# A change to a kernel

A Trainium2 kernel in Tile for eight cores. Each change is traced through the code before it is run; then its result is given, and at the end why.

## The inputs

From the reference program:

~~~python
kernel_name = 'mk_flamingo_gated_d1_seqx_r8_5860fe'
~~~

The reference program's inputs, by name, type and shape, before any split over the cores:

~~~text
x: bfloat16 [64, 64, 128]
ctx_1024: bfloat16 [64, 64, 128]
g_xattn: bfloat16 [1]
g_ffn: bfloat16 [1]
L0_xattn_ln1_g: bfloat16 [128]
L0_xattn_ln1_b: bfloat16 [128]
L0_xattn_ln2_g: bfloat16 [128]
L0_xattn_ln2_b: bfloat16 [128]
L0_xattn_Wq: bfloat16 [128, 128]
L0_xattn_Wk: bfloat16 [128, 128]
L0_xattn_Wv: bfloat16 [128, 128]
L0_xattn_Wfc: bfloat16 [128, 128]
L0_ffn_Wg: bfloat16 [128, 8]
L0_ffn_Ws1: bfloat16 [128, 256]
L0_ffn_Ws3: bfloat16 [128, 256]
L0_ffn_Ws2: bfloat16 [256, 128]
L0_ffn_We1: bfloat16 [8, 128, 256]
L0_ffn_We3: bfloat16 [8, 128, 256]
L0_ffn_We2: bfloat16 [8, 256, 128]
~~~

## The kernel

This version passes the check below.

~~~python
import numpy as np
import concourse.bass as bass
from concourse import mybir
F32 = mybir.dt.float32
BF = mybir.dt.bfloat16
HF = mybir.dt.float16
ACT = mybir.ActivationFunctionType
ALU = mybir.AluOpType
AX = mybir.AxisListType
EPS = 1e-5
SCALE = 8 ** -0.5
def input_shard_spec():
    core = ("core_a", "core_b", "hbm")
    return {"x": (core, None, None), "ctx_1024": (core, None, None)}
def kernel(tc, ins, outs):
    nc = tc.nc
    out = outs[0]
    groups = [list(range(8))]
    pid = nc.sync.partition_id()
    with (
        tc.sbuf_pool(name="const", bufs=1) as cp,
        tc.psum_pool(name="ps", bufs=1) as pp,
    ):
        def ps(shape, dt, tag, bufs):
            return pp.tile(shape, dt, name=tag, tag=tag, bufs=bufs)
        tiles = {}
        def sb(shape, dt, name, h=None):
            if (name, h) not in tiles:
                tiles[name, h] = cp.tile(shape, dt, name=name if h is None else "%s_%d" % (name, h))
            return tiles[name, h]
        pB = lambda shape, dt=F32: ps(shape, dt, "b", 7)
        x = sb([128, 4, 128], BF, "x")
        c = sb([128, 4, 128], BF, "c")
        ident = sb([128, 128], HF, "ident")
        ident_dram = nc.inline_tensor(np.eye(128, dtype=np.float16))
        msk_np = np.zeros((128, 2), np.float32)
        for p in range(128):
            msk_np[p, (p // 8) % 2] = 1.0
        msk = sb([128, 2], F32, "msk")
        msk_dram = nc.inline_tensor(msk_np)
        prm = sb([128, 4], BF, "prm")
        prmf = sb([128, 4], F32, "prmf")
        gts = sb([128, 2], BF, "gts")
        wq = sb([128, 128], BF, "wq")
        wqm = sb([128, 544], BF, "wqm")
        wk = sb([128, 128], BF, "wk")
        wv = sb([128, 128], BF, "wv")
        wfc = sb([128, 128], BF, "wfc")
        wfm = sb([128, 2, 128], BF, "wfm")
        wg = sb([128, 8], BF, "wg")
        w1 = sb([128, 9, 256], BF, "w1")
        w3 = sb([128, 9, 256], BF, "w3")
        w2 = sb([128, 9, 2, 128], BF, "w2")
        vbd = sb([128, 4, 8, 2, 17], HF, "vbd")
        neghalf = sb([128, 2], F32, "neghalf")
        ones = sb([128, 1], BF, "ones")
        base = sb([128, 1], F32, "base")
        flag = sb([1, 1], F32, "flag")
        eps = sb([128, 2], F32, "eps")
        dum = sb([128, 512], BF, "dum")
        tg = sb([128, 2], F32, "tg")
        tg3 = sb([128, 1], F32, "tg3")
        def load():
            lnp = [ins["L0_xattn_" + k][:].unsqueeze(1) for k in ("ln1_g", "ln1_b", "ln2_g", "ln2_b")]
            for q in (0, 2):
                for dst, key in ((c, "ctx_1024"), (x, "x")):
                    nc.sync.dma_start(out=dst[:, q:q + 2], in_=ins[key][:, :, :].flatten().rearrange("(t p d) -> p t d", t=4, p=128)[:, q:q + 2])
            nc.scalar.preload_act_table_set("natural_log_exp_and_others")
            nc.sync.dma_start(out=ident[:], in_=ident_dram[:, :])
            nc.sync.dma_start(out=wq[:], in_=ins["L0_xattn_Wq"][:, :])
            for i, k in enumerate(("g_xattn", "g_ffn")):
                nc.gpsimd.dma_start(out=gts[:, i:i + 1], in_=ins[k][:].unsqueeze(0).to_broadcast([128, 1]))
            for i in (2, 3):
                nc.gpsimd.dma_start(out=prm[:, i:i + 1], in_=lnp[i])
            for i in (0, 1):
                nc.sync.dma_start(out=prm[:, i:i + 1], in_=lnp[i])
            nc.sync.dma_start(out=wk[:], in_=ins["L0_xattn_Wk"][:, :])
            nc.sync.dma_start(out=wv[:], in_=ins["L0_xattn_Wv"][:, :])
            nc.sync.dma_start(out=msk[:], in_=msk_dram[:, :])
            nc.sync.dma_start(out=wfc[:], in_=ins["L0_xattn_Wfc"][:, :])
            nc.sync.dma_start(out=w1[:, 8], in_=ins["L0_ffn_Ws1"][:, :])
            nc.sync.dma_start(out=w3[:, 8], in_=ins["L0_ffn_Ws3"][:, :])
            nc.sync.dma_start(out=wg[:], in_=ins["L0_ffn_Wg"][:, :])
            nc.sync.dma_start(out=w2[:, 8], in_=ins["L0_ffn_Ws2"].rearrange("(p c) d -> p c d", c=2))
            for e0 in (0, 2, 4, 6):
                nc.sync.dma_start(out=w1[:, e0:e0 + 2], in_=ins["L0_ffn_We1"][e0:e0 + 2].rearrange("e d f -> d e f"))
                nc.sync.dma_start(out=w3[:, e0:e0 + 2], in_=ins["L0_ffn_We3"][e0:e0 + 2].rearrange("e d f -> d e f"))
                nc.sync.dma_start(out=w2[:, e0:e0 + 2], in_=ins["L0_ffn_We2"][e0:e0 + 2].rearrange("e (p c) d -> p e c d", c=2))
            nc.vector.memset(dum[:], 0.0)
            nc.vector.memset(wqm[:], 0.0)
            nc.vector.memset(vbd[:], 0.0)
            nc.gpsimd.memset(vbd[0:64, :, :, 0, 16:17], 1.0)
            nc.gpsimd.memset(vbd[64:128, :, :, 1, 16:17], 1.0)
            nc.gpsimd.memset(neghalf[:], -0.5)
            nc.gpsimd.memset(ones[:], 1.0)
            nc.gpsimd.memset(base[:], float(np.exp(SCALE)))
            nc.gpsimd.memset(eps[:, 0:1], EPS)
            nc.gpsimd.memset(eps[:, 1:2], EPS * EPS)
        def weights0a():
            nc.gpsimd.tensor_copy(out=wqm[:].rearrange("p (j r) -> p j r", j=4)[:, :, 0:128].rearrange("p j (g e) -> p j g e", g=4)[:, :, :, 0:8],
                                  in_=wq[:].rearrange("p (g j e) -> p j g e", g=4, j=4))
        def weights0b():
            nc.gpsimd.tensor_copy(out=prmf[:, 0:2], in_=prm[:, 0:2])
            nc.gpsimd.tensor_copy(out=prmf[:, 2:4], in_=prm[:, 2:4])
        def weights1():
            for i in range(2):
                nc.gpsimd.tensor_scalar(out=wfm[:, i], in0=wfc[:], scalar1=msk[:, i:i + 1], scalar2=None, op0=ALU.mult)
        def gates0():
            nc.scalar.activation(out=tg[:], in_=gts[:], func=ACT.Exp, scale=2.0)
        def gates1():
            nc.gpsimd.tensor_scalar(out=tg[:], in0=tg[:], scalar1=1.0, scalar2=None, op0=ALU.add)
        def gates2():
            nc.vector.reciprocal(out=tg[:], in_=tg[:])
        def gates3():
            nc.gpsimd.tensor_scalar(out=tg[:], in0=tg[:], scalar1=-2.0, scalar2=1.0, op0=ALU.mult, op1=ALU.add)
            nc.gpsimd.tensor_scalar(out=tg3[:], in0=tg[:, 1:2], scalar1=1.0 / 3.0, scalar2=None, op0=ALU.mult)
        hot = [None]
        redo = [False]
        coll = [None]
        def fill(n, cols=512):
            if redo[0]:
                return
            if hot[0] is None:
                hot[0] = ps([128, 512], F32, "acc", 1)
            for _ in range(n):
                nc.tensor.matmul(hot[0][:, 0:cols], dum[:, 0:128], dum[:, 0:cols], start=True, stop=True, skip_group_check=True)
        S = [dict() for _ in range(4)]
        shared = {}
        rec_all = sb([128, 4, 8, 2], F32, "rec")
        chk = {}
        def check0():
            r = rec_all[:].rearrange("p a b c -> p (a b c)")
            a, b = sb([128, 64], BF, "ck_a"), sb([128, 64], BF, "ck_b")
            nc.gpsimd.tensor_scalar(out=a[:], in0=r, scalar1=1e-30, scalar2=None, op0=ALU.is_ge)
            nc.gpsimd.tensor_scalar(out=b[:], in0=r, scalar1=1e25, scalar2=None, op0=ALU.is_le)
            nc.gpsimd.tensor_tensor(out=a[:], in0=a[:], in1=b[:], op=ALU.mult)
        def check1():
            chk["ps"] = pB([1, 64])
            nc.tensor.matmul(chk["ps"][:], ones[:], sb([128, 64], BF, "ck_a")[:], start=True, stop=True)
        def check2():
            nc.vector.tensor_reduce(out=flag[:], in_=chk["ps"][:], axis=AX.X, op=ALU.min)
        def ln_stats(h):
            mv, st = sb([128, 2, 2], F32, "mv", h), sb([128, 2, 6], F32, "st", h)
            for k in range(2):
                nc.vector.bn_stats(out=st[:, k], in_=(c, x)[k][:, h])
            for k in range(2):
                nc.vector.bn_aggr(out=mv[:, k], in_=st[:, k])
        def ln_rstd(h):
            mv, rs = sb([128, 2, 2], F32, "mv", h), sb([128, 2], F32, "rs", h)
            nc.scalar.activation(out=rs[:, 0:1], in_=mv[:, 0, 1:2], func=ACT.Ln, bias=eps[:, 0:1])
            nc.scalar.activation(out=rs[:, 1:2], in_=mv[:, 1, 1:2], func=ACT.Ln, scale=1.0 + EPS, bias=eps[:, 1:2])
            nc.scalar.activation(out=rs[:], in_=rs[:], func=ACT.Exp, scale=-0.5)
        def ln_z(h, k, eng):
            z, mv, rs = sb([128, 2, 128], HF, "z", h), sb([128, 2, 2], F32, "mv", h), sb([128, 2], F32, "rs", h)
            (nc.gpsimd if eng == "pool" else nc.vector).tensor_scalar(out=z[:, k], in0=(c, x)[k][:, h], scalar1=mv[:, k, 0:1], scalar2=rs[:, k:k + 1],
                                                                      op0=ALU.subtract, op1=ALU.mult)
        def ln_tr(h):
            S[h]["zT"] = pB([128, 2, 128], HF)
            for k in range(2):
                nc.tensor.transpose(S[h]["zT"][:, k], sb([128, 2, 128], HF, "z", h)[:, k], ident[:])
        def ln_out(h, k, eng):
            dst = S[h]["sT" if k == 0 else "tT"] = sb([128, 128], HF, "sT" if k == 0 else "tT", h)
            g_, b_ = prmf[:, 2 * k:2 * k + 1], prmf[:, 2 * k + 1:2 * k + 2]
            if eng == "act":
                nc.scalar.activation(out=dst[:], in_=S[h]["zT"][:, k], func=ACT.Identity, scale=g_, bias=b_)
            else:
                nc.vector.tensor_scalar(out=dst[:], in0=S[h]["zT"][:, k], scalar1=g_, scalar2=b_, op0=ALU.mult, op1=ALU.add)
        def copy(eng):
            return nc.scalar.copy if eng == "act" else nc.vector.tensor_copy
        def kv_mm(h):
            S[h]["kv"] = pB([128, 2, 128])
            nc.tensor.matmul(S[h]["kv"][:, 0], wk[:], S[h]["sT"][:], start=True, stop=True)
            nc.tensor.matmul(S[h]["kv"][:, 1], S[h]["sT"][:], wv[:], start=True, stop=True)
        def k_ev(h, eng):
            S[h]["kT"] = sb([128, 2, 64], HF, "kT", h)
            copy(eng)(out=S[h]["kT"][:].rearrange("d b q -> d (b q)"), in_=S[h]["kv"][:, 0])
        def q_mm(h):
            S[h]["qps"] = pB([128, 4, 128])
            S[h]["qm"] = sb([128, 4, 2, 64], HF, "qm", h)
            for j in range(4):
                nc.tensor.matmul(S[h]["qps"][:, j], wqm[:, 128 * j:128 * j + 128], S[h]["tT"][:], start=True, stop=True)
        def q_ev(h, jj, eng):
            copy(eng)(out=S[h]["qm"][:, 2 * jj:2 * jj + 2].rearrange("d j b q -> d j (b q)"), in_=S[h]["qps"][:, 2 * jj:2 * jj + 2])
        def v_ev(h, eng):
            for bp in range(2):
                r = slice(64 * bp, 64 * bp + 64)
                ov_, iv = vbd[r, h, :, bp, 0:16], S[h]["kv"][r, 1].rearrange("k (h w) -> k h w", h=8)
                if eng == "act":
                    nc.scalar.activation(out=ov_, in_=iv, func=ACT.Identity, scale=tg[r, 0:1])
                else:
                    nc.vector.tensor_scalar(out=ov_, in0=iv, scalar1=tg[r, 0:1], scalar2=None, op0=ALU.mult)
        def scores(h):
            s = S[h]
            if h % 2 == 0:
                shared["sps"] = [pB([128, 2, 256]) for _ in range(4)]
            s["sps"] = [t[:, h % 2] for t in shared["sps"]]
            s["E"] = sb([128, 4, 4, 64], BF, "E", h)
            for g in range(4):
                for bp in range(2):
                    nc.tensor.matmul(s["sps"][g][64 * bp:64 * bp + 64], s["kT"][32 * g:32 * g + 32, bp],
                                     s["qm"][32 * g:32 * g + 32, :, bp], start=True, stop=True)
        def exps(h, g):
            nc.scalar.activation(out=S[h]["E"][:, g].rearrange("k j q -> k (j q)"), in_=S[h]["sps"][g], func=ACT.Exp, scale=SCALE)
        def av(h):
            s = S[h]
            s["O"] = pB([128, 8, 2, 17])
            for hp in range(8):
                g, jj = hp // 2, 2 * (hp % 2)
                nc.tensor.matmul(s["O"][:, hp], s["E"][:, g, jj:jj + 2].rearrange("k j q -> k (j q)"),
                                 vbd[:, h, hp].rearrange("k b w -> k (b w)"), start=True, stop=True)
        def norm(h):
            O, On = S[h]["O"], sb([128, 2, 8, 16], HF, "On", h)
            nc.vector.reciprocal(out=rec_all[:, h], in_=O[:, :, :, 16])
            nc.vector.tensor_tensor(out=On[:].rearrange("k b h w -> k h b w"), in0=O[:, :, :, 0:16],
                                    in1=rec_all[:, h].unsqueeze(3).to_broadcast([128, 8, 2, 16]), op=ALU.mult)
        def o_tr(h):
            S[h]["OTp"] = pB([128, 2, 128], HF)
            for bp in range(2):
                nc.tensor.transpose(S[h]["OTp"][:, bp], sb([128, 2, 8, 16], HF, "On", h)[:, bp].rearrange("k h w -> k (h w)"), ident[:])
        def o_ev(h, eng):
            OT = sb([128, 2, 2, 64], HF, "OT", h)
            copy(eng)(out=OT[:].rearrange("d i b q -> d b i q"), in_=S[h]["OTp"][:].rearrange("d b (i q) -> d b i q", i=2))
        def proj(h):
            y = S[h]["y"] = pB([128, 128])
            OT = sb([128, 2, 2, 64], HF, "OT", h)
            nc.tensor.matmul(y[:], ident[:], x[:, h], start=True, stop=False)
            for i in range(2):
                nc.tensor.matmul(y[:], OT[:, i].rearrange("d b q -> d (b q)"), wfm[:, i], start=False, stop=(i == 1))
        def x1_copy(h, eng):
            copy(eng)(out=sb([128, 128], F32, "x1", h)[:], in_=S[h]["y"][:])
        def ln2_stats(h):
            mv, st = sb([128, 2], F32, "mv2", h), sb([128, 6], F32, "st2", h)
            nc.vector.bn_stats(out=st[:], in_=S[h]["y"][:])
            nc.vector.bn_aggr(out=mv[:], in_=st[:])
        def ln2_rstd(h, eng):
            mv, rs = sb([128, 2], F32, "mv2", h), sb([128, 1], F32, "rs2", h)
            if eng == "act" and not redo[0]:
                nc.scalar.activation(out=rs[:], in_=mv[:, 1:2], func=ACT.Ln, bias=eps[:, 0:1])
                nc.scalar.activation(out=rs[:], in_=rs[:], func=ACT.Exp, scale=-0.5)
            else:
                nc.gpsimd.tensor_scalar(out=rs[:], in0=mv[:, 1:2], scalar1=EPS, scalar2=None, op0=ALU.add)
                nc.gpsimd.tensor_tensor(out=rs[:], in0=rs[:], in1=neghalf[:, 0:1], op=ALU.pow)
        def ln2_z(h, eng):
            (nc.gpsimd if eng == "pool" else nc.vector).tensor_scalar(
                out=sb([128, 128], HF, "z2", h)[:], in0=sb([128, 128], F32, "x1", h)[:], scalar1=sb([128, 2], F32, "mv2", h)[:, 0:1],
                scalar2=sb([128, 1], F32, "rs2", h)[:], op0=ALU.subtract, op1=ALU.mult)
        def ln2_tr(h):
            S[h]["zTp"] = pB([128, 128], HF)
            nc.tensor.transpose(S[h]["zTp"][:], sb([128, 128], HF, "z2", h)[:], ident[:])
        def ln2_ev(h, eng):
            S[h]["z2T"] = sb([128, 128], HF, "z2T", h)
            copy(eng)(out=S[h]["z2T"][:], in_=S[h]["zTp"][:])
        def logits(h):
            S[h]["lg"] = pB([128, 8])
            nc.tensor.matmul(S[h]["lg"][:], S[h]["z2T"][:], wg[:], start=True, stop=True)
        def gate0(h):
            nc.vector.tensor_scalar(out=sb([128, 8], F32, "lc", h)[:], in0=S[h]["lg"][:], scalar1=1e-30, scalar2=16.64, op0=ALU.add, op1=ALU.min)
        def gate1(h):
            lc, mx, rp = sb([128, 8], F32, "lc", h), sb([128, 8], F32, "mx", h), sb([128, 8], F32, "rp", h)
            nc.vector.max(out=mx[:], in_=lc[:])
            nc.vector.memset(mx[:, 2:8], 3e38)
            rl = sb([128, 8], F32, "rl", h)
            nc.vector.reciprocal(out=rl[:], in_=lc[:])
            nc.vector.match_replace(out=rp[:], in_to_replace=mx[:], in_values=lc[:], imm_value=1e30)
            nc.vector.scalar_tensor_tensor(out=sb([128, 8], F32, "ml", h)[:], in0=rp[:], scalar=1e29, in1=rl[:], op0=ALU.is_ge, op1=ALU.mult)
        def gate_sig(h):
            nc.scalar.activation(out=sb([128, 8], F32, "sg", h)[:], in_=sb([128, 8], F32, "lc", h)[:], func=ACT.Silu)
        def gate2(h):
            gm, den = sb([128, 8], F32, "gm", h), sb([128, 1], F32, "den", h)
            nc.vector.tensor_tensor(out=gm[:], in0=sb([128, 8], F32, "ml", h)[:], in1=sb([128, 8], F32, "sg", h)[:], op=ALU.mult)
            nc.vector.tensor_reduce(out=den[:], in_=gm[:], axis=AX.X, op=ALU.add)
            nc.vector.reciprocal(out=den[:], in_=den[:])
            nc.vector.tensor_scalar(out=sb([128, 8], HF, "w", h)[:], in0=gm[:], scalar1=den[:], scalar2=None, op0=ALU.mult)
        def wb_mm(h, k):
            wb = S[h]["wb%d" % k] = pB([128, 4, 128])
            for ee in range(4):
                nc.tensor.matmul(wb[:, ee], sb([128, 8], HF, "w", h)[:, 4 * k + ee:4 * k + ee + 1].to_broadcast([128, 128]), ident[:], start=True, stop=True)
        def wb_ev(h, k):
            nc.scalar.copy(out=sb([128, 4, 128], HF, "wbs%d" % k, h)[:], in_=S[h]["wb%d" % k][:])
        def xw_mul(h, k, eng):
            zb = S[h]["z2T"][:].unsqueeze(1).to_broadcast([128, 4, 128])
            w_ = S[h]["wb%d" % k] if eng == "psum" else sb([128, 4, 128], HF, "wbs%d" % k, h)
            (nc.gpsimd if eng == "pool" else nc.vector).tensor_tensor(out=sb([128, 8, 128], HF, "xw", h)[:, 4 * k:4 * k + 4], in0=zb, in1=w_[:], op=ALU.mult)
        def f_shared(h):
            t = S[h]["h1_0"] = pB([128, 2, 2, 128])
            for i, w_ in ((0, w1), (1, w3)):
                for f in range(2):
                    nc.tensor.matmul(t[:, i, f], w_[:, 8, f::2], S[h]["z2T"][:], start=True, stop=True)
        def f_h1(h, m):
            t = S[h]["h1_%d" % m] = pB([128, 2, 2, 128])
            for ee in range(2):
                for f in range(2):
                    nc.tensor.matmul(t[:, ee, f], w1[:, 2 * m - 2 + ee, f::2], S[h]["z2T"][:], start=True, stop=True)
        def f_silu(h, m):
            t = S[h]["h1_%d" % m]
            if m == 0:
                nc.scalar.activation(out=sb([128, 2, 128], BF, "sl0", h)[:], in_=t[:, 0], func=ACT.Silu)
            else:
                nc.scalar.activation(out=sb([128, 2, 2, 128], BF, "sl%d" % m, h)[:], in_=t[:], func=ACT.Silu)
        def f_h3(h, m):
            t = S[h]["h3_%d" % m] = pB([128, 2, 2, 128])
            for ee in range(2):
                for f in range(2):
                    e = 2 * m - 2 + ee
                    nc.tensor.matmul(t[:, ee, f], w3[:, e, f::2], sb([128, 8, 128], HF, "xw", h)[:, e], start=True, stop=True)
        def f_ev3(h, m):
            nc.scalar.copy(out=sb([128, 2, 2, 128], BF, "e3%d" % m, h)[:], in_=S[h]["h3_%d" % m][:])
        def f_mul(h, m, eng):
            if m == 0:
                nc.vector.tensor_tensor(out=sb([128, 2, 128], BF, "hh0", h)[:], in0=sb([128, 2, 128], BF, "sl0", h)[:], in1=S[h]["h1_0"][:, 1], op=ALU.mult)
                return
            in1 = S[h]["h3_%d" % m] if eng == "psum" else sb([128, 2, 2, 128], BF, "e3%d" % m, h)
            flat = lambda t: t[:].rearrange("p e f q -> p (e f q)")
            (nc.gpsimd if eng == "pool" else nc.vector).tensor_tensor(out=flat(sb([128, 2, 2, 128], BF, "hh%d" % m, h)), in0=flat(sb([128, 2, 2, 128], BF, "sl%d" % m, h)),
                                                                      in1=flat(in1), op=ALU.mult)
        def f_w2(h, m):
            if "acc" not in shared:
                shared["acc"] = ps([128, 2, 128], F32, "acc", 1)
            a = shared["acc"][:, h % 2]
            if m == 0:
                hh = sb([128, 2, 128], BF, "hh0", h)
                for f in range(2):
                    nc.tensor.matmul(a, hh[:, f], w2[:, 8, f], start=(f == 0), stop=(f == 1), skip_group_check=True)
                return
            hh = sb([128, 2, 2, 128], BF, "hh%d" % m, h)
            for ee in range(2):
                for f in range(2):
                    nc.tensor.matmul(a, hh[:, ee, f], w2[:, 2 * m - 2 + ee, f], start=False, stop=(f == 1), skip_group_check=True)
        def slow_scores(h):
            s = S[h]
            for hg in range(2):
                sp = pB([128, 8, 64])
                for hd in range(8):
                    g, j = (8 * hg + hd) // 4, hd % 4
                    for bp in range(2):
                        nc.tensor.matmul(sp[64 * bp:64 * bp + 64, hd], s["qm"][32 * g:32 * g + 32, j, bp], s["kT"][32 * g:32 * g + 32, bp], start=True, stop=True)
                top = sb([128, 8, 1], F32, "slow_top")
                nc.vector.tensor_reduce(out=top[:, :, 0], in_=sp[:], axis=AX.X, op=ALU.max)
                dif = sb([128, 8, 64], F32, "slow_dif")
                nc.vector.tensor_tensor(out=dif[:], in0=sp[:], in1=top[:].to_broadcast([128, 8, 64]), op=ALU.subtract)
                pw = sb([128, 8, 64], HF, "slow_pw")
                nc.gpsimd.tensor_tensor(out=pw[:].rearrange("p a b -> p (a b)"), in0=base[:].to_broadcast([128, 512]),
                                        in1=dif[:].rearrange("p a b -> p (a b)"), op=ALU.pow)
                pt = pB([128, 2, 4, 64], HF)
                for hd in range(8):
                    for bp in range(2):
                        r = slice(64 * bp, 64 * bp + 64)
                        nc.tensor.transpose(pt[r, hd // 4, hd % 4], pw[r, hd], ident[r, r])
                nc.vector.tensor_copy(out=s["E"][:, 2 * hg:2 * hg + 2], in_=pt[:])
        every = [nc.dram_tensor("every%d" % h, [8, 128, 128], BF) for h in range(4)]
        flags = sb([1, 8, 1], F32, "flags")
        good = sb([1, 1], mybir.dt.int32, "good")
        ov = out[:, :, :].flatten().rearrange("(r t c x) -> t c r x", r=8, t=4, c=16)
        def mine(h):
            nc.vector.scalar_tensor_tensor(out=sb([128, 128], BF, "mine", h)[:], in0=shared["acc"][:, h % 2], scalar=tg3[:, 0:1],
                                           in1=sb([128, 128], F32, "x1", h)[:], op0=ALU.mult, op1=ALU.add)
        def send(h, one=None):
            cc, i = coll[0], h if one is None else one
            inc = cc.remote_dma_broadcast_einops(every[h][:, :, :], sb([128, 128], BF, "mine", h)[:], remote_sem=cc.sems[i], repeat="R p f -> S R p f")
            if one is None:
                cc.wait_inc(cc.sems[h], inc, acquire=[every[h][:, :, :]])
            elif h == 3:
                cc.wait_inc(cc.sems[i], 4 * inc, acquire=[e[:, :, :] for e in every])
        def store(h, eng=nc.sync):
            eng.dma_start(out=ov[h], in_=every[h][:, :, :].flatten().rearrange("(r c x) -> c r x", r=8, c=16))
        def sendflag():
            cc = coll[0]
            inc = cc.remote_dma_broadcast_einops(flags[:], flag[:], remote_sem=cc.sems[4], repeat="R p f -> S p R f")
            cc.wait_inc(cc.sems[4], inc, acquire=[flags[:]])
        def allflags():
            nc.vector.tensor_reduce(out=good[:], in_=flags[:].rearrange("p r f -> p (r f)"), axis=AX.X, op=ALU.min)
        def preload():
            nc.scalar.preload_act_table_set("silu_and_others")
        order = [
            (ln_stats, 0), (ln_stats, 1), (ln_rstd, 0), (ln_stats, 3), (ln_rstd, 1), (weights0a,), (ln_z, 0, 1, 'pool'), (ln_z, 0, 0, 'dve'), (gates0,),
            (ln_stats, 2), (ln_rstd, 3), (gates1,), (ln_tr, 0), (fill, 3), (ln_z, 1, 0, 'dve'), (ln_rstd, 2), (ln_z, 3, 1, 'pool'), (ln_z, 3, 0, 'dve'),
            (gates2,), (ln_z, 1, 1, 'dve'), (ln_tr, 1), (ln_z, 2, 1, 'dve'), (weights0b,), (ln_tr, 3), (fill, 1), (ln_z, 2, 0, 'pool'),
            (ln_out, 0, 0, 'dve'), (ln_out, 1, 1, 'dve'), (ln_out, 0, 1, 'act'), (kv_mm, 0), (ln_out, 1, 0, 'dve'), (gates3,), (q_mm, 1),
            (k_ev, 0, 'act'), (ln_out, 3, 1, 'dve'), (q_mm, 0), (weights1,), (ln_out, 3, 0, 'dve'), (q_ev, 1, 1, 'act'), (kv_mm, 1), (v_ev, 0, 'dve'),
            (q_mm, 3), (q_ev, 0, 1, 'act'), (kv_mm, 3), (q_ev, 0, 0, 'act'), (ln_tr, 2), (fill, 3), (v_ev, 1, 'dve'), (q_ev, 1, 0, 'act'),
            (ln_out, 2, 1, 'act'), (q_ev, 3, 1, 'dve'), (k_ev, 1, 'act'), (q_ev, 3, 0, 'dve'), (q_mm, 2), (ln_out, 2, 0, 'dve'), (scores, 0),
            (q_ev, 2, 0, 'act'), (v_ev, 3, 'dve'), (scores, 1), (kv_mm, 2), (fill, 5), (exps, 0, 3), (k_ev, 3, 'dve'), (q_ev, 2, 1, 'dve'),
            (exps, 0, 0), (exps, 1, 2), (exps, 0, 1), (exps, 0, 2), (exps, 1, 1), (av, 0), (fill, 1), (exps, 1, 3), (exps, 1, 0), (norm, 0),
            (k_ev, 2, 'act'), (av, 1), (v_ev, 2, 'act'), (scores, 2), (scores, 3), (norm, 1), (o_tr, 0), (fill, 1), (exps, 2, 2), (exps, 3, 2),
            (o_tr, 1), (fill, 1), (o_ev, 0, 'act'), (o_ev, 1, 'dve'), (exps, 3, 3), (proj, 0), (exps, 2, 1), (proj, 1), (fill, 2), (exps, 2, 3),
            (ln2_stats, 0), (x1_copy, 1, 'act'), (exps, 2, 0), (x1_copy, 0, 'dve'), (ln2_stats, 1), (exps, 3, 0), (av, 2), (exps, 3, 1),
            (ln2_rstd, 1, 'pool'), (ln2_rstd, 0, 'act'), (norm, 2), (av, 3), (fill, 1), (preload,), (norm, 3), (ln2_z, 0, 'pool'), (o_tr, 2), (fill, 1),
            (ln2_z, 1, 'dve'), (o_tr, 3), (check0,), (ln2_tr, 0), (ln2_tr, 1), (fill, 1), (o_ev, 2, 'act'), (o_ev, 3, 'dve'), (ln2_ev, 0, 'act'),
            (proj, 3), (ln2_ev, 1, 'act'), (proj, 2), (logits, 0), (ln2_stats, 3), (f_h1, 0, 3), (f_h1, 0, 2), (ln2_stats, 2), (f_silu, 0, 3),
            (f_h1, 1, 3), (ln2_rstd, 3, 'pool'), (f_h1, 1, 4), (x1_copy, 2, 'dve'), (f_silu, 0, 2), (gate0, 0), (f_shared, 0), (gate1, 0),
            (ln2_rstd, 2, 'pool'), (f_h1, 0, 1), (gate_sig, 0), (f_silu, 1, 4), (logits, 1), (f_h1, 1, 1), (gate0, 1), (gate2, 0), (f_silu, 0, 0),
            (f_h1, 0, 4), (ln2_z, 2, 'pool'), (gate_sig, 1), (check1,), (fill, 1), (f_silu, 1, 1), (check2,), (gate1, 1), (x1_copy, 3, 'act'),
            (wb_mm, 0, 0), (sendflag,), (f_silu, 1, 3), (wb_mm, 0, 1), (f_mul, 0, 0, 'psum'), (ln2_tr, 2), (f_silu, 0, 1), (f_h1, 1, 2), (gate2, 1),
            (f_w2, 0, 0), (wb_ev, 0, 1), (f_shared, 1), (ln2_z, 3, 'pool'), (f_silu, 1, 2), (xw_mul, 0, 0, 'psum'), (wb_mm, 1, 0),
            (xw_mul, 0, 1, 'pool'), (wb_mm, 1, 1), (f_silu, 1, 0), (ln2_ev, 2, 'dve'), (ln2_tr, 3), (wb_ev, 1, 0), (f_h3, 0, 2), (f_mul, 1, 0, 'psum'),
            (f_h3, 0, 1), (ln2_ev, 3, 'act'), (xw_mul, 1, 1, 'psum'), (f_h1, 2, 4), (f_silu, 0, 4), (xw_mul, 1, 0, 'pool'), (logits, 3), (f_h1, 2, 2),
            (f_mul, 0, 2, 'psum'), (f_ev3, 0, 1), (f_h3, 1, 3), (f_h3, 0, 3), (f_silu, 2, 4), (allflags,), (f_shared, 3), (gate0, 3),
            (f_mul, 0, 1, 'pool'), (gate1, 3), (f_shared, 2), (gate_sig, 3), (f_ev3, 0, 3), (f_h3, 1, 2), (logits, 2), (f_w2, 0, 2), (f_silu, 2, 2),
            (gate2, 3), (f_h3, 0, 4), (f_ev3, 1, 2), (f_w2, 0, 1), (f_h1, 3, 2), (f_mul, 0, 3, 'dve'), (f_ev3, 0, 4), (f_mul, 1, 2, 'pool'),
            (f_h1, 3, 1), (gate0, 2), (gate1, 2), (f_w2, 0, 3), (gate_sig, 2), (f_ev3, 1, 3), (f_h1, 2, 3), (f_h3, 1, 1), (f_mul, 0, 4, 'dve'),
            (f_silu, 3, 2), (f_h3, 1, 4), (f_mul, 1, 3, 'dve'), (f_w2, 0, 4), (f_ev3, 1, 1), (gate2, 2), (f_w2, 1, 0), (f_w2, 1, 3), (f_ev3, 1, 4),
            (f_w2, 1, 2), (wb_mm, 3, 1), (f_mul, 1, 1, 'dve'), (f_silu, 2, 0), (wb_mm, 2, 1), (mine, 0), (f_silu, 2, 3), (wb_mm, 2, 0),
            (f_mul, 2, 0, 'psum'), (send, 0), (f_w2, 1, 1), (wb_ev, 3, 1), (f_mul, 1, 4, 'dve'), (f_h1, 3, 3), (xw_mul, 2, 0, 'psum'), (f_h1, 2, 1),
            (f_silu, 3, 1), (xw_mul, 3, 1, 'pool'), (f_w2, 1, 4), (f_silu, 3, 3), (f_w2, 2, 0), (xw_mul, 2, 1, 'psum'), (f_h1, 3, 4), (f_h3, 2, 2),
            (f_silu, 2, 1), (f_h3, 2, 1), (mine, 1), (f_h3, 2, 3), (f_silu, 3, 4), (f_mul, 2, 2, 'psum'), (send, 1), (f_h3, 2, 4), (f_ev3, 2, 1),
            (f_h3, 3, 3), (f_mul, 2, 3, 'psum'), (f_w2, 2, 2), (f_silu, 3, 0), (f_h3, 3, 4), (f_mul, 2, 1, 'pool'), (f_mul, 2, 4, 'psum'),
            (f_ev3, 3, 3), (wb_mm, 3, 0), (f_w2, 2, 3), (wb_ev, 3, 0), (f_mul, 3, 0, 'psum'), (f_w2, 2, 4), (f_mul, 3, 4, 'psum'),
            (f_mul, 3, 3, 'pool'), (f_w2, 2, 1), (f_w2, 3, 0), (f_w2, 3, 4), (xw_mul, 3, 0, 'pool'), (mine, 2), (f_w2, 3, 3), (send, 2), (f_h3, 3, 2),
            (f_h3, 3, 1), (f_mul, 3, 2, 'psum'), (f_mul, 3, 1, 'psum'), (f_w2, 3, 2), (f_w2, 3, 1), (mine, 3), (send, 3),
        ]
        REPLAY = (av, norm, o_tr, o_ev, proj, x1_copy, ln2_stats, ln2_rstd, ln2_z, ln2_tr, ln2_ev, logits, gate0, gate1, gate_sig, gate2,
                  wb_mm, wb_ev, xw_mul, f_shared, f_h1, f_silu, f_h3, f_ev3, f_mul, f_w2, mine)
        def gather(n):
            return tc.collective(replica_groups=groups, shared_outs=[e[:, :, :] for e in every] + ([flags[:]] if n > 4 else []), sems=n)
        with tc.manual_schedule():
            with gather(5) as coll[0]:
                load()
                fill(10)
                for f, *args in order:
                    f(*args)
            with tc.If(pid == 0):
                for h in range(4):
                    store(h)
            safe = nc.values_load(good[0:1, 0:1], min_val=0, max_val=128)
            with tc.If(safe < 128):
                redo[0] = True
                for h in range(4):
                    slow_scores(h)
                for f, *args in order:
                    if f in REPLAY:
                        f(*args)
                with gather(1) as coll[0]:
                    for h in range(4):
                        send(h, 0)
                for h in range(4):
                    store(h, nc.gpsimd)
~~~

## The check

Each version is built for the chip and then run in the instruction-level simulator with its race detector on. The run must end, and the outputs must be finite and agree with the reference within bounds. A version can fail by a data race, a semaphore race, a deadlock, NaN or inf, wrong values, a read of memory that it has not written, or a refusal by the build. The simulator fills memory that was never written with NaN and refuses most reads of bytes that still belong to an earlier tile. Tile gives a tile its slot at its first write; tiles of one tag take their slots in the order in which the code first writes them, while other ready work may be reordered; a deadlock over slots is found when the kernel is built.

## Change 1, to the kernel above

~~~diff
--- before.py
+++ after.py
@@ -132,7 +132,7 @@
             r = rec_all[:].rearrange("p a b c -> p (a b c)")
             a, b = sb([128, 64], BF, "ck_a"), sb([128, 64], BF, "ck_b")
             nc.gpsimd.tensor_scalar(out=a[:], in0=r, scalar1=1e-30, scalar2=None, op0=ALU.is_ge)
-            nc.gpsimd.tensor_scalar(out=b[:], in0=r, scalar1=1e25, scalar2=None, op0=ALU.is_le)
+            nc.gpsimd.tensor_scalar(out=b[:], in0=r, scalar1=1e-29, scalar2=None, op0=ALU.is_le)
             nc.gpsimd.tensor_tensor(out=a[:], in0=a[:], in1=b[:], op=ALU.mult)
         def check1():
             chk["ps"] = pB([1, 64])
~~~

### Trace

1. The diff has one hunk, in `check0`. The constant `scalar2=None` operation that fills `ck_b` changes its bound: `scalar1=1e25` becomes `scalar1=1e-29` with `op0=ALU.is_le`. The touched buffer is `ck_b` [128,64] BF, read from `rec_all` [128,4,8,2]. No tag, shape, semaphore or PSUM tile changes.

2. Value of the check. `norm` writes `rec_all[:, h]` as the reciprocal of `O[..., 16]`, the sum of 64 exponentials. For ordinary scores that sum is in the tens or hundreds, so rec is near 0.01. `is_ge 1e-30` gives 1 and `is_le 1e-29` gives 0, so the product in `ck_a` is 0 in all 64 columns.

3. Propagation. `check1` multiplies `ones` by `ck_a`: 64 zeros. `check2` takes the minimum: `flag` = 0. `sendflag` gathers eight zeros and `allflags` sets `good` = 0. `safe` is 0, inside `min_val=0, max_val=128`, so `tc.If(safe < 128)` is taken on every core. All cores agree, so no core enters `gather(1)` alone. The bound therefore does not damage the output directly; it makes the fallback produce it.

4. Build. The fallback is already traced in the passing kernel, and an immediate changes no slot, operand legality or dependency. Build refusal and a slot deadlock are closed by the identical instruction list.

5. Does `slow_scores` compute the same E? For hg=0, hd=0: g=0, j=0; hd=7: g=1, j=3. For hg=1, hd=7: g=3, j=3. `sp[64*bp:..., hd]` holds queries by keys; both bp values and eight heads fill all 128 by 512 entries, one 2 KiB bank. `dif` is at most 0, and `base` = exp(SCALE), so the power is exp(SCALE*dif), at most 1: no overflow in HF. The transpose puts keys on partitions at `pt[r, hd // 4, hd % 4]`, copied to `E[:, 2*hg:2*hg+2]`: g and j match what `av` reads. Subtracting the row maximum cancels in `norm`, so the values agree.

6. Do the sources survive? `qm`, `kT`, `vbd`, `wfm`, `x`, `tg3` and the weights are const-pool tiles, each with its own name, not overwritten by the replay. Every row of `pt` and `sp` is written before its read, so NaN fill is not met.

7. PE row tiles: in one `sp` bank, heads 0 to 3 use row group 0 and heads 4 to 7 row group 32, with the same output quadrants. The Trainium skill warns on its PSUM page that TensorE writes from different row tiles into one bank and quadrant can collide. The fast path keeps one `sps` tile per g; this path does not. At the boundary, hd=3 bp=1 writes quadrants 2 and 3, hd=4 bp=0 quadrants 0 and 1, and hd=4 bp=1 returns to 2 and 3. No printed line separates them by a wait. This remains open: a real hazard on the chip, while whether the simulator's detector counts two writes of one PE queue is not shown.

8. Replay of the layers. `ln2_rstd` with `redo[0]` takes the gpsimd `pow` branch, so Ln and Exp are not needed after `preload` of the silu set; Silu and copies remain. `f_w2` reuses `shared["acc"]`: (0,0) starts half 0, its m=2,1,3,4 follow, then (1,0) clears the bank's bits after h=0 is complete. `mine(0)` precedes (2,0), and `mine(1)` reads half 1 before (3,0). The sums are intact.

9. Second exchange. `send(h, 0)` puts four broadcasts on `sems[0]` and waits once at h=3 for `4 * inc`, the full total, so no partial count is consumed. Could a peer overwrite `every` while core 0's first `store` still reads it? `gather(1)` lists every `every[h]` in `shared_outs`; its entry protocol is not printed. The final `store(h, nc.gpsimd)` follows the acquired `every` and rewrites `out`; Tile tracks the overlap with the earlier sync store.

10. Weighing. The changed bound forces the fallback, which is numerically equivalent. The riskiest access is the mixed row-group writing of `sp` in step 7, possible rather than certain; next is the reuse of `every`, guarded by `shared_outs`. The forecast is a pass, with E rewritten by `nc.vector.tensor_copy(out=s["E"][:, 2 * hg:2 * hg + 2], in_=pt[:])` and the final stores carrying the right result; a PSUM conflict is the main alternative.

Verdict before the run: it passes the check (chance of passing: 66 in 100).

### Result

The version failed with a data race.

~~~text
concourse.bass_interp.WorkerRaceCondition: Worker process crashed during simulation: 1 (exit code 1), 2 (exit code 1), 3 (exit code 1), 4 (exit code 1), 5 (exit code 1), 6 (exit code 1), 7 (exit code 1), 8 (exit code 1)
Worker 1 raised bass_rust.PsumBankConflict: PSUM bank conflict (core 0): PE WRITE(b_1114) and the earlier PE WRITE(b_1114) both use PSUM bank 2, partitions 0-31, and nothing orders them: the earlier instruction is PE instruction #822 and engine PE is only synchronized with PE instructions through #792. PSUM collision: two Tensor Engine matmuls from different row tiles (stationary operands at SBUF partitions 0 and 32, tiling mode 32x64) write the same PSUM bank quadrant (partitions 0-63 and 0-63) without ordering. The PE array runs different row tiles of one tiling mode concurrently; on trn2 th [cut]
Prior Instruction I-1121 :  PE Matmult out=[dt.float32@b_1114_set+192:[[512, 64], [1, 64]]] in=[dt.float16@kT_0_282_set:[[128, 32], [1, 64]], dt.float16@qm_0_287_set+384:[[512, 32], [1, 64]]] start_tensor_calc=True stop_tensor_calc=True tile_size=(32, 64) tile_position=(0, 0) ldweights=False  layer=timed_kernel
Current Instruction I-1123 :  PE Matmult out=[dt.float32@b_1114_set+256:[[512, 64], [1, 64]]] in=[dt.float16@kT_0_282_set+4096:[[128, 32], [1, 64]], dt.float16@qm_0_287_set+16384:[[512, 32], [1, 64]]] start_tensor_calc=True stop_tensor_calc=True tile_size=(32, 64) tile_position=(32, 0) ldweights=False  layer=timed_kernel
Prior Instruction Traceback:
File "kernel.py", line 428, in kernel
slow_scores(h)
File "kernel.py", line 336, in slow_scores
nc.tensor.matmul(sp[64 * bp:64 * bp + 64, hd], s["qm"][32 * g:32 * g + 32, j, bp], s["kT"][32 * g:32 * g + 32, bp], start=True, stop=True)
~~~

## Trying a fix

Step 7 found it: in `b_1114`, core 0, I-1121 (+192, head 3, row tile 0) and I-1123 (+256, head 4, row tile 32) share partitions 0-63 unordered. Each `g` needs its own score bank. The `pt` transposes at rows 0 and 64 write disjoint quadrants.

~~~diff
--- before.py
+++ after.py
@@ -329,23 +329,22 @@
         def slow_scores(h):
             s = S[h]
-            for hg in range(2):
-                sp = pB([128, 8, 64])
-                for hd in range(8):
-                    g, j = (8 * hg + hd) // 4, hd % 4
+            for g in range(4):
+                sp = pB([128, 4, 64])
+                for j in range(4):
                     for bp in range(2):
-                        nc.tensor.matmul(sp[64 * bp:64 * bp + 64, hd], s["qm"][32 * g:32 * g + 32, j, bp], s["kT"][32 * g:32 * g + 32, bp], start=True, stop=True)
-                top = sb([128, 8, 1], F32, "slow_top")
+                        nc.tensor.matmul(sp[64 * bp:64 * bp + 64, j], s["qm"][32 * g:32 * g + 32, j, bp], s["kT"][32 * g:32 * g + 32, bp], start=True, stop=True)
+                top = sb([128, 4, 1], F32, "slow_top")
                 nc.vector.tensor_reduce(out=top[:, :, 0], in_=sp[:], axis=AX.X, op=ALU.max)
-                dif = sb([128, 8, 64], F32, "slow_dif")
-                nc.vector.tensor_tensor(out=dif[:], in0=sp[:], in1=top[:].to_broadcast([128, 8, 64]), op=ALU.subtract)
-                pw = sb([128, 8, 64], HF, "slow_pw")
-                nc.gpsimd.tensor_tensor(out=pw[:].rearrange("p a b -> p (a b)"), in0=base[:].to_broadcast([128, 512]),
+                dif = sb([128, 4, 64], F32, "slow_dif")
+                nc.vector.tensor_tensor(out=dif[:], in0=sp[:], in1=top[:].to_broadcast([128, 4, 64]), op=ALU.subtract)
+                pw = sb([128, 4, 64], HF, "slow_pw")
+                nc.gpsimd.tensor_tensor(out=pw[:].rearrange("p a b -> p (a b)"), in0=base[:].to_broadcast([128, 256]),
                                         in1=dif[:].rearrange("p a b -> p (a b)"), op=ALU.pow)
-                pt = pB([128, 2, 4, 64], HF)
-                for hd in range(8):
+                pt = pB([128, 4, 64], HF)
+                for j in range(4):
                     for bp in range(2):
                         r = slice(64 * bp, 64 * bp + 64)
-                        nc.tensor.transpose(pt[r, hd // 4, hd % 4], pw[r, hd], ident[r, r])
-                nc.vector.tensor_copy(out=s["E"][:, 2 * hg:2 * hg + 2], in_=pt[:])
+                        nc.tensor.transpose(pt[r, j], pw[r, j], ident[r, r])
+                nc.vector.tensor_copy(out=s["E"][:, g], in_=pt[:])
         every = [nc.dram_tensor("every%d" % h, [8, 128, 128], BF) for h in range(4)]
         flags = sb([1, 8, 1], F32, "flags")
~~~

Each `sp` now takes writes from one row tile only, and a reused slot waits for the VectorE readers of its old tile. The fallback takes 32 tiles of tag `b` instead of 16, each short-lived, so the seven slots should suffice. The values reach the same places in `E`. The main risk is a second fault in the fallback that this one hid, such as the second exchange or the stores of all eight cores. Chance of passing: 77 in 100.

The patched version passed the check.

The run confirms that the fallback passes with a score tile for each `g`, and that its second exchange and final stores raise no fault; the patched version was not run on a chip. The patch cures the fault: the writes of two row tiles no longer meet unordered in one bank and quadrant. The counts of 32 and 16 tiles above are those of `slow_scores` alone; the replay takes more tiles of tag `b`. A separate tile for each `g` is one cure, not the only one the rule allows: a wait between the row tiles would also meet it. The forced fallback is kept. What it gives up is the batching of eight heads per pass. No other place needs mending.

## Why change 1 failed

The rule stands in the Trainium skill's PSUM page: TensorE writes from different row tiles of one tiling mode may not meet unsynchronised in one bank and quadrant, and disjoint columns do not help.

A chip would be harmed: the page reports error 1004 at four or more fp32 columns per matmul, and these write 64. Before the change, each column of `ck_a` summed to 128, so `safe < 128` was false and the arm was not executed.

The trace in hindsight. Step 7 found the rule and the boundary between heads 3 and 4, then left it open: "while whether the simulator's detector counts two writes of one PE queue is not shown". It called the hazard real on a chip, but allowed that queue order might satisfy the detector. The PSUM page makes an exception of row tiles and leaves their synchronisation to software, and the stated check fails a version for a data race, which is how this bank conflict was counted. `sp` mixing g=0 and g=1, against one `sps` tile per g in `scores`, settled it before the run.

Step 10 therefore ranked a certain conflict as merely "possible rather than certain".

Step 7's account of the boundary is true, but the reported pair is met one matmul earlier than its return to quadrants 2 and 3.

Step 4 rightly closed the build by identical instructions, but that says nothing of an arm now executed for the first time. Step 9's doubt about `every` names no proven fault; those lines stand unchanged in the patched version, which passed. Its values in step 5 and its sums in step 8 hold. Step 9's wording that `send` waits once at h=3 is loose: `cc.wait_inc` only declares the count, and the later stores that read `every` wait for it.

To carry over. When a changed constant sends execution into an arm that the data never entered before, check that arm as new code; in particular, check whether matmuls from different row tiles of one tiling mode write one PSUM bank and quadrant without a wait.
